# A change to a kernel

A Trainium2 kernel in raw Bass. Each change is traced through the code before it is run; then its result is given, and at the end why.

## The inputs

The reference program's inputs, by name, type and shape:

~~~text
L0_attn_x: float32 [16, 256, 128]
L0_attn_W_qkv: float32 [384, 128]
L0_attn_W_out: float32 [128, 128]
L0_ffn_centroids: float32 [16, 128]
L0_ffn_expert_biases: float32 [16]
L0_ffn_Wr: float32 [16, 128, 128]
L0_ffn_br: float32 [16, 128]
L0_ffn_Ws: float32 [2, 128, 128]
L0_ffn_bs: float32 [2, 128]
L1_attn_ln_gamma: float32 [128]
L1_attn_ln_beta: float32 [128]
L1_attn_w_qkv: float32 [128, 3072]
L1_attn_w_out: float32 [1024, 128]
L1_ffn_w1_w: float32 [512, 128]
L1_ffn_w1_s: float32 [512]
L1_ffn_w2_w: float32 [512, 128]
L1_ffn_w2_s: float32 [512]
L1_ffn_h1_w: float32 [512, 512]
L1_ffn_h1_s: float32 [512]
L1_ffn_h2_w: float32 [512, 512]
L1_ffn_h2_s: float32 [512]
L1_ffn_w3_w: float32 [128, 512]
L1_ffn_w3_s: float32 [128]
~~~

## The kernel

This version passes the check below. Parts that the changes do not touch are left out, as marked.

~~~python
import concourse.bass as bass
from concourse import mybir
from contextlib import ExitStack
def block_kernel(nc, x, w, const, out):
    F32 = mybir.dt.float32
    F32R = mybir.dt.float32r
    U32 = mybir.dt.uint32
    ALU = mybir.AluOpType
    ACT = mybir.ActivationFunctionType
    AX = mybir.AxisListType
    P = 128
    SEQS, LEN, E = x.shape
    T = LEN // P
# ... lines 14 to 16 left out
    EXPERTS, PER_BANK = 16, 4
    UNITS_B = T * EXPERTS // PER_BANK
    HEADS, D = 16, 64
    PAIRS = HEADS // 2
    INNER = HEADS * D
    BLK = 512
    BLOCKS = 3 * INNER // BLK
    HALF = D // 2
    QUAD = P // HALF
    QUADS = HEADS // QUAD
    HID_T = 512 // P
    LAYERS = 4
    CHUNKS = 4
    CHUNK = SEQS * T // CHUNKS
    LA, MOE, SA, FFN = range(LAYERS)
    ctx = ExitStack()
    with ctx:
        def sb(name, shape, dt=F32):
            return ctx.enter_context(nc.sbuf_tensor(name, shape, dt))
        def sem(name):
            return ctx.enter_context(nc.semaphore(name))
# ... lines 38 to 53 left out
        iota = sb("iota", [P, EXPERTS])
        own = sb("own", [P, EXPERTS])
# ... lines 56 to 60 left out
        centT = sb("centT", [P, EXPERTS])
        ix8 = sb("ix8", [P, T, 8], U32)
        ebias = sb("ebias", [P, EXPERTS])
# ... lines 64 to 71 left out
        wF = sb("wF", [P, (2 + 2 * HID_T) * HID_T * P])
        w1T, w2T = wF[:, 0:HID_T * P], wF[:, HID_T * P:2 * HID_T * P]
        h1T, h2T = (wF[:, (2 + k * HID_T) * HID_T * P:(2 + (k + 1) * HID_T) * HID_T * P]
# ... lines 75 to 80 left out
        first_set, second_set, third_set = ExitStack(), ExitStack(), ExitStack()
        def carver(work, size):
            top = [0]
            def carve(*shape):
                n = 1
                for s in shape:
                    n *= s
                a = work[:, top[0]:top[0] + n]
                top[0] += n
                assert top[0] <= size
                names = "abcde"[:len(shape)]
                if len(shape) > 1:
                    a = a.rearrange(f"p ({' '.join(names)}) -> p {' '.join(names)}",
# ... lines 94 to 100 stand in the diff
        gT = first_set.enter_context(nc.sbuf_tensor("gT", [P, 2, LEN], F32R))
# ... lines 102 to 113 stand in the diff
        sx_hi = second_set.enter_context(nc.sbuf_tensor("sx_hi", [P, 2, LEN], F32R))
        sx_lo = second_set.enter_context(nc.sbuf_tensor("sx_lo", [P, 2, LEN], F32R))
        second_set.close()
        THIRD = 2 * 2 * 2 * LEN + 3 * HID_T * LEN + 2 * T * E
        work3 = third_set.enter_context(nc.sbuf_tensor("work3", [P, THIRD], F32))
        def pair(name, *shape):
            return [third_set.enter_context(nc.sbuf_tensor(f"{name}_{part}", [P, *shape], F32R))
                    for part in ("hi", "lo")]
        h2S = pair("h2", HID_T, HID_T * P)
        hS, f1S = pair("fh", HID_T, LEN), pair("ff", HID_T, LEN)
        third_set.enter_context(nc.sbuf_tensor("gap", [P, SECOND - THIRD - 2 * (HID_T * HID_T * P + 2 * HID_T * LEN)],
                                               F32))
        w1S, w2S = pair("w1", HID_T * P), pair("w2", HID_T * P)
        h1S, xS = pair("h1", HID_T, HID_T * P), pair("fx", LEN)
# ... lines 128 to 133 left out
        bank = [ctx.enter_context(nc.psum_tensor(f"bank{b}", [P, BLK], F32)) for b in range(8)]
# ... lines 135 to 144 left out
        x_ready = [sem(f"x_ready{l}") for l in (LA, MOE)]
        a_qk, a_v = sem("a_qk"), sem("a_v")
        y_ready = [sem(f"y_ready{l}") for l in range(LAYERS)]
# ... lines 148 to 165 left out
        def i_is(i, *ns):
            return isinstance(i, int) and i in ns
        class Chain:
            def __init__(self, eng, s, per_step):
                self.eng, self.s, self.n = eng, s, per_step
            def begin(self, i):
                self.i, self.k = i, 0
            def mark(self, ins):
                ins.then_inc(self.s, 1)
                self.k += 1
            def need(self, back=0):
                self.eng.wait_ge(self.s, reached(self.i * self.n + self.k - back))
            def need_apart(self):
                wait_apart(self.eng, self.s, self.i * self.n + self.k, s_x[0], 16)
            def end(self):
                assert self.k == self.n, (self.k, self.n)
# ... lines 182 to 199 left out
        def norm_vector(dve, r, ch, y_of, y_count=1, fine=False):
            def stats(src):
                for t in range(T):
                    ch.mark(nc.vector.bn_stats(stat[:, t, :], src(t)))
            def aggregate(i, p):
                ch.need_apart()
# ... lines 206 to 208 left out
            def post_stats(i, p):
                dve.wait_ge(y_ready[r - 1], (i + 1) * y_count)
                stats(lambda t: y_of(p)[:, t, :])
            def post_apply(i, p):
                dve.wait_ge(n_rstd[r], i * ROUNDS[r] + 1)
                dve.wait_ge(n_x[r], reached(i))
                for t in range(T):
                    ins = nc.vector.tensor_scalar(yn[:, t, :], y_of(p)[:, t, :], mv[:, t, 0:1],
                                                  rstd[:, t:t + 1], ALU.subtract, ALU.mult)
                ins.then_inc(n_yn[r], 1)
            def pre_stats(k):
                def piece(i, p):
# ... lines 221 to 223 left out
                    else:
                        ch.need()
# ... lines 226 to 232 left out
            def pre_apply(k):
                final = k == PRE[r] - 1
                def piece(i, p):
# ... lines 236 to 238 left out
                    for t in range(T):
                        src = tile_of(X, i, t).rearrange("p a e -> p (a e)") if k == 0 else xa[:, t, :]
                        ins = nc.vector.tensor_scalar((xn if final else xa)[:, t, :], src, mv[:, t, 0:1],
                                                      rstd[:, t:t + 1], ALU.subtract, ALU.mult)
                        if not final:
                            ch.mark(ins)
# ... lines 245 to 253 left out
        def rstd_pool(pool, r, i, k):
            wait_apart(pool, n_stats[r], i * ROUNDS[r] + k + 1, s_nhalf, 1)
            nc.gpsimd.tensor_scalar(ve[:, :], mv[:, :, 1], EPS, None, ALU.add).then_inc(p_chain[r], 1)
            pool.wait_ge(p_chain[r], i * ROUNDS[r] + k + 1)
            nc.gpsimd.tensor_tensor(rstd[:, :], ve[:, :], nhalf[:, 0:T], ALU.pow).then_inc(n_rstd[r], 1)
# ... lines 259 to 262 left out
        def norm_pool(pool, r, i, k):
            rstd_pool(pool, r, i, k)
# ... lines 265 to 286 left out
        carve = carver(la_work, LA_WORK)
# ... lines 288 to 315 left out
        def la_qk_tensor(pe, i, p):
            pe.wait_ge(x_ready[LA], i + 1)
# ... lines 318 to 321 left out
        def la_v_tensor(pe, i, p):
            pe.wait_ge(x_ready[LA], i + 1)
# ... lines 324 to 328 left out
        def la_feat_vector(dve, i, p, part):
            if part == 0:
# ... lines 331 to 366 left out
        def la_mask_vector(dve, i, g, t):
            u = 2 * g + t
            tri4 = tri[:, :].rearrange("p (o l) -> p o l", o=1).to_broadcast([P, LA_PER_GROUP, P])
            dve.wait_ge(a_s, UNITS_A * i + u + 1)
            dve.wait_ge(a_nd, reached(G4 * i + g - 1))
            nc.vector.tensor_tensor(at[:, u % 4, :, :], SC[u % 4][:, :].rearrange("p (j l) -> p j l", j=LA_PER_GROUP),
                                    tri4, ALU.mult).then_inc(a_m, 1)
# ... lines 374 to 385 left out
        def la_state_vector(dve, i):
            dve.wait_ge(a_sg, i + 1)
            dve.wait_ge(a_nd, reached(G4 * i))
            nc.vector.tensor_tensor(state, STB, sm[:, :, :].rearrange("p h c -> p (h c)"), ALU.mult)\
# ... lines 390 to 406 left out
        def la_divide_vector(dve, i):
# ... lines 408 to 413 left out
            nc.vector.tensor_tensor(
                o.rearrange("p t (h c) -> p (t h) c", c=LA_D), NH[:, :, 0:LA_D],
                rden.rearrange("p (h c) -> p h c", c=1).to_broadcast([P, T * LA_HEADS, LA_D]), ALU.mult)\
# ... lines 417 to 425 left out
        def la_turn_scalar(act, i):
            act.wait_ge(a_ot, i + 1)
            act.wait_ge(y_ready[LA], reached(i))
            nc.scalar.activation(oT, TB[:, 0:LEN], ACT.Copy).then_inc(a_oT, 1)
        def la_out_tensor(pe, i):
# ... lines 431 to 434 left out
            ins.then_inc(y_ready[LA], 1)
# ... lines 436 to 453 left out
        def first_apply_vector(dve, c):
# ... lines 455 to 457 left out
            for k in range(CHUNK):
                ins = nc.vector.tensor_scalar(zxn[:, c % 2, k, :], X[:, c * CHUNK + k, :],
                                              zmv[:, c % 2, k, 0:1], zrstd[:, c % 2, k:k + 1],
                                              ALU.subtract, ALU.mult)
# ... lines 462 to 483 left out
            ins.then_inc(z_xnT, 1)
        LA_LAG = 2
        carve = carver(moe_work, MOE_WORK)
        zr = carve(T, EXPERTS)
        t8 = carve(T, 8)
        ixf = carve(T, 2)
        nm = carve(T)
        ez = carve(T, EXPERTS)
        zs = carve(T)
# ... lines 493 to 499 stand in the diff
        XPAIRS = EXPERTS // 2
        RB, XB, YB_M = bank[1], bank[2:6], bank[6:8]
        DVE_PAIRS, FAR = 3 * XPAIRS // 4, 3
        def moe_y(p):
            return YB_M[p][:, 0:T * E].rearrange("p (t e) -> p t e", t=T)
        def pairs_done(i, k):
            return DVE_PAIRS * i + 3 * (k // 4) + k % 4 + 1
        def far_done(i, k):
            return 2 * i + k // 4 + 1
# ... lines 509 to 511 left out
        y_ready[MOE] = b_main
        def moe_router_tensor(pe, i, p):
            pe.wait_ge(x_ready[MOE], i + 1)
            pe.wait_ge(b_lo, reached(i))
            for t in range(T):
                ins = nc.tensor.matmul(RB[:, t * EXPERTS:(t + 1) * EXPERTS], xT[:, p, t * P:(t + 1) * P],
                                       centT[:, :], start=True, stop=True)
            ins.then_inc(b_z, 1)
        def moe_gates_tensor(pe, i, p):
            pe.wait_ge(b_g, i + 1)
# ... lines 522 to 528 stand in the diff
                dve.wait_ge(b_z, i + 1)
                bias = ebias[:, :].rearrange("p (o e) -> p o e", o=1).to_broadcast([P, T, EXPERTS])
                dve.wait_ge(b_e, reached(i))
                ch.mark(nc.vector.tensor_tensor(zr, RB[:, 0:T * EXPERTS].rearrange("p (t e) -> p t e", t=T),
                                                bias, ALU.add))
            elif part == 1:
                ch.need_apart()
                for t in range(T):
                    ch.mark(nc.vector.max(t8[:, t, :], zr[:, t, :]))
            elif part == 2:
                ch.need_apart()
                nc.vector.tensor_scalar(nm, t8[:, :, 0], -1.0, None, ALU.mult).then_inc(b_nm, 1)
                for t in range(T):
                    ch.mark(nc.vector.max_index(ix8[:, t, :], t8[:, t, :], zr[:, t, :]))
# ... lines 543 to 565 stand in the diff
        def moe_router_scalar(act, i, p):
            act.wait_ge(b_nm, i + 1)
            act.wait_ge(b_g, reached(i))
            for t in range(T):
                nc.scalar.activation(ez[:, t, :], zr[:, t, :], ACT.Exp, bias=nm[:, t:t + 1],
                                     accum_out=zs[:, t:t + 1])
            for t in range(T):
                ins = nc.scalar.activation(e2[:, t, :], t8[:, t, 0:2], ACT.Exp, bias=nm[:, t:t + 1])
            ins.then_inc(b_e, 1)
        def moe_gates_scalar(act, i, p):
            act.wait_ge(b_gt, i + 1)
            act.wait_ge(b_gk, reached(XPAIRS * (i - 1)))
            act.wait_ge(b_sh, reached(i - 1))
            nc.scalar.activation(gT[:, p, :], RB[:, 256:256 + LEN], ACT.Copy).then_inc(b_gs, 1)
# ... lines 580 to 583 left out
        def moe_spread_tensor(pe, i, p, k):
            if k == 0:
                pe.wait_ge(b_lo, i + 1)
            if k % 4 == FAR:
                pe.wait_ge(b_ge, reached(far_done(i, k) - 1))
            else:
                pe.wait_ge(b_xg, reached(pairs_done(i, k) - 3))
            for e in range(2):
                ins = nc.tensor.matmul(XB[k % 4][:, e * LEN:(e + 1) * LEN], sel[:, 2 * k + e, :], gT[:, p, :],
                                       start=True, stop=True)
            ins.then_inc(b_gk, 1)
        def moe_scaled_vector(dve, i, k):
            dve.wait_ge(b_main, reached(XPAIRS * i + k - 3))
            wait_apart(dve, b_gk, XPAIRS * i + k + 1, s_x[0], 16)
            x2 = seq_cols(XnT, i).rearrange("p (o l) -> p o l", o=1).to_broadcast([P, 2, LEN])
            nc.vector.tensor_tensor(xg[:, k % 4, :].rearrange("p (o l) -> p o l", o=2),
                                    XB[k % 4][:, :].rearrange("p (o l) -> p o l", o=2), x2, ALU.mult)\
# ... lines 601 to 605 left out
        def moe_far_pool(pool, i, k):
            pool.wait_ge(b_main, reached(XPAIRS * i + k - 3))
            wait_apart(pool, b_ge, far_done(i, k), s_nhalf, 1)
            x2 = seq_cols(XnT, i).rearrange("p (o l) -> p o l", o=1).to_broadcast([P, 2, LEN])
            nc.gpsimd.tensor_tensor(xg[:, k % 4, :].rearrange("p (o l) -> p o l", o=2),
                                    gs.rearrange("p (o l) -> p o l", o=2), x2, ALU.mult).then_inc(b_xgp, 1)
# ... lines 612 to 618 left out
                ins = nc.tensor.matmul(moe_y(p)[:, t, :], gT[:, p, tokens], br_hi[:, :], start=False, stop=False)
            ins.then_inc(b_sh, 1)
        def moe_pair_tensor(pe, i, p, k):
            if k % 4 == FAR:
                pe.wait_ge(b_xgp, far_done(i, k))
            else:
                pe.wait_ge(b_xg, pairs_done(i, k))
            for e in range(2):
                for t in range(T):
                    x_ = xg[:, k % 4, e * LEN + t * P:e * LEN + (t + 1) * P]
# ... lines 629 to 638 stand in the diff
        oTs = carve(2, PAIRS, LEN)
        assert MOE_END <= 3 * QUAD * T * LEN + 2 * PAIRS * LEN
        nmax = carve(HEADS, T)
        psum_ = carve(HEADS, T)
        prec = carve(HEADS, T)
        V = carve(2, T, INNER)
        QT = carve(2, QUADS, 2 * LEN)
        KT = carve(2, QUADS, 2 * LEN)
        rc = carve(2, BLK)
        rs_ = carve(2, BLK)
        SB_, PB, VB, OB = bank[1:5], bank[5:7], bank[7], bank[0]
        UB_ = {"q": SB_[0], "k": SB_[1], "v": VB}
        c_s, c_max, c_exp, c_rec, c_pn, c_pna, c_t, c_pta, c_ptv, c_v, c_oe, c_y = (
            sem(n) for n in ("c_s", "c_max", "c_exp", "c_rec", "c_pn", "c_pna", "c_t", "c_pta", "c_ptv", "c_v", "c_oe", "c_y"))
# ... lines 653 to 663 left out
        def sa_weights_pool(pool, part):
            for b in range(BLOCKS):
                c = slice(b * BLK, (b + 1) * BLK)
                if part == 0:
# ... lines 668 to 689 left out
        def sa_unit_tensor(pe, i, p, a, kind, bank_):
            if a == 0 and kind == KINDS[0]:
                pe.wait_ge(c_x, i + 1)
            if kind == "v":
                t, b = a // 2, a % 2
                tokens, columns = slice(t * P, (t + 1) * P), slice(2 * INNER + b * BLK, 2 * INNER + (b + 1) * BLK)
                ins = split_product(bank_[:, :], (sx_hi[:, p, tokens], sx_lo[:, p, tokens]),
                                    (w_hi[:, columns], w_lo[:, columns]), True, True)
            else:
                for s in range(2):
                    c0 = "qk".index(kind) * INNER + (2 * a + s) * P
# ... lines 701 to 703 left out
        def sa_rope_vector(dve, i, a, kind, bank_, part):
            ru = 2 * a + "qk".index(kind)
            src = bank_[:, :].rearrange("p (s l) -> p s l", s=2)
            if part == 0:
                dve.wait_ge(c_junit, units_done(i, a, kind))
                dve.wait_ge(c_rope, reached(i * ROPES + ru - 1))
                table = rope_cos[:, :].rearrange("p (o l) -> p o l", o=1).to_broadcast([P, 2, LEN])
# ... lines 711 to 714 left out
            if kind == "q":
                ins = nc.vector.scalar_tensor_tensor(dst, src, D ** -0.5, table, ALU.mult, ALU.mult)
            else:
                ins = nc.vector.tensor_tensor(dst, src, table, ALU.mult)
            if part == 1:
# ... lines 720 to 729 left out
        def sa_scores_tensor(pe, i, p, a):
            n = i * QUADS + a
            pe.wait_ge(c_rope, ropes_done(i, a, "k"))
            pe.wait_ge(c_exp, QUAD * n)
            for t in range(T):
                for s in range(2):
                    for j in range(QUAD):
# ... lines 737 to 742 left out
        def sa_max_vector(dve, i, a, j):
            n = i * QUADS + a
            dve.wait_ge(c_s, QUAD * n + j + 1)
            nc.vector.tensor_reduce(nmax[:, QUAD * a + j, :], SB_[j][:, :].rearrange("p (t k) -> p t k", t=T),
                                    AX.X, ALU.max, negate=True).then_inc(c_max, 1)
        def sa_exp_scalar(act, i, a, j):
            n, h = i * QUADS + a, QUAD * a + j
            act.wait_ge(c_max, QUAD * n + j + 1)
            act.wait_ge(c_t, reached(QUAD * (n - 2) + j + 1))
# ... lines 752 to 755 left out
        def sa_rec_vector(dve, i, a, k):
            n, h = i * QUADS + a, QUAD * a + 2 * k
            dve.wait_ge(c_exp, QUAD * n + 2 * k + 2)
            nc.vector.reciprocal(prec[:, h:h + 2, :], psum_[:, h:h + 2, :]).then_inc(c_rec, 1)
        def sa_norm_pool(pool, i, a, j):
            n, h = i * QUADS + a, QUAD * a + j
            wait_apart(pool, c_rec, 2 * n + j // 2 + 1, s_nhalf, 1)
            parts = prec[:, h, :].rearrange("p (t o) -> p t o", o=1).to_broadcast([P, T, LEN])
            nc.gpsimd.tensor_tensor(pr[:, a % 2, j, :, :], pr[:, a % 2, j, :, :], parts, ALU.mult).then_inc(c_pn, 1)
        def sa_norm_scalar(act, i, a, j):
            n, h = i * QUADS + a, QUAD * a + j
            act.wait_ge(c_rec, 2 * n + j // 2 + 1)
            for t in range(T):
                ins = nc.scalar.activation(pr[:, a % 2, j, t, :], pr[:, a % 2, j, t, :], ACT.Copy,
                                           scale=prec[:, h, t:t + 1])
# ... lines 771 to 777 stand in the diff
                pe.wait_ge(c_pta, 2 * n + j - 1)
            for kt in range(T):
                for t in range(T):
                    ins = nc.tensor.transpose(PB[j % 2][:, kt * LEN + t * P:kt * LEN + (t + 1) * P],
                                              pr[:, a % 2, j, t, kt * P:(kt + 1) * P], ident[:, :])
            ins.then_inc(c_t, 1)
        def sa_turn_scalar(act, i, a, j):
            n = i * QUADS + a
            act.wait_ge(c_t, QUAD * n + j + 1)
            act.wait_ge(c_v, reached(2 * (n - 1) + 1))
            nc.scalar.activation(pT[:, j, :, :], PB[j % 2][:, :].rearrange("p (t q) -> p t q", t=T), ACT.Copy)\
                .then_inc(c_pta, 1)
        def sa_turn_vector(dve, i, a, j):
            n = i * QUADS + a
            dve.wait_ge(c_t, QUAD * n + j + 1)
# ... lines 793 to 795 left out
        def sa_pv_tensor(pe, i, p, a, k):
# ... lines 797 to 802 left out
            for kt in range(T):
                for e in range(2):
                    h = QUAD * a + 2 * k + e
# ... lines 806 to 818 left out
        def sa_out_scalar(act, i, t, bank_):
# ... lines 820 to 822 left out
            nc.scalar.activation(ysb[:, t, :], bank_[:, 0:E], ACT.Copy).then_inc(y_ready[SA], 1)
# ... lines 824 to 835 left out
        carve = carver(work3, THIRD)
# ... lines 837 to 846 left out
        d_whi, d_w, d_xhi, d_x, d_hhi, d_hs, d_fhi, d_fs = (
            sem(n) for n in ("d_whi", "d_w", "d_xhi", "d_x", "d_hhi", "d_hs", "d_fhi", "d_fs"))
        ffn_weights = [(w1T, w1S[0][:, :], w1S[1][:, :]), (w2T, w2S[0][:, :], w2S[1][:, :])]
        for full, parts in ((h1T, h1S), (h2T, h2S)):
            ffn_weights += [(full[:, k, :], parts[0][:, k, :], parts[1][:, k, :]) for k in range(HID_T)]
        def ffn_weights_scalar(act, pieces):
            for k in pieces:
                nc.scalar.activation(ffn_weights[k][1], ffn_weights[k][0], ACT.Copy).then_inc(d_whi, 1)
        def ffn_weights_vector(dve, pieces):
            for k in pieces:
# ... lines 857 to 870 stand in the diff
            wait_apart(pool, d_square, i + 1, s_nhalf, 1)
            nc.gpsimd.tensor_tensor(cube[:, p, :], cube[:, p, :], part, ALU.mult).then_inc(d_cube, 1)
            wait_apart(pool, d_cube, i + 1, s_nhalf, 1)
            nc.gpsimd.tensor_tensor(cube[:, p, :], cube[:, p, :], part, ALU.subtract).then_inc(d_excess, 1)
        def ffn_excess_scalar(act, i, p):
            row = excess[:, bass.ds(i, 1)] if not isinstance(i, int) else excess[:, i:i + 1]
            act.wait_ge(d_excess, i + 1)
            nc.scalar.activation(cube[:, p, :], cube[:, p, :], ACT.Abs, accum_out=row).then_inc(d_checked, 1)
        def ffn_row_vector(dve):
# ... lines 880 to 886 left out
        def ffn_ternary_vector(dve):
            dve.wait_ge(d_count, 1)
            nc.vector.tensor_scalar(ternary[:, :], VB[0:1, 0:1], 0.0, None, ALU.is_equal)\
# ... lines 890 to 923 left out
        def ffn_in_vector(dve, i):
            for m in range(2):
                dve.wait_ge(d_tanh, 2 * i + m + 1)
                dve.wait_ge(d_h, reached(2 * (i - 1) + m + 1))
                nc.vector.scalar_tensor_tensor(gg[:, m, :, :].rearrange("p k l -> p (k l)"),
                                               tg[:, m, :, :].rearrange("p k l -> p (k l)"), 1.0, GB[m][:, :],
                                               ALU.add, ALU.mult).then_inc(d_gg, 1)
# ... lines 931 to 933 left out
                for k in range(2):
                    ob = 2 * m + k
                    ins = nc.vector.scalar_tensor_tensor(hT[:, ob, :], UB[m][:, k * LEN:(k + 1) * LEN],
                                                         s12[:, ob:ob + 1], gg[:, m, k, :], ALU.mult, ALU.mult)
# ... lines 938 to 952 left out
        def ffn_out_tensor(pe, i):
            pe.wait_ge(d_a2, 2 * (i + 1))
            pe.wait_ge(y_ready[FFN], reached(i))
# ... lines 956 to 962 left out
        def ffn_out_vector(dve, i, p):
            dve.wait_ge(d_y, i + 1)
            nc.vector.tensor_tensor(yf[:, p, :, :], Yt,
                                    s3[:, :].rearrange("p (o e) -> p o e", o=1).to_broadcast([P, T, E]), ALU.mult)\
                .then_inc(y_ready[FFN], 1)
        block = ctx.enter_context(nc.Block())
        @block.sync
        def _(sp):
            xv = x.rearrange("b (t p) e -> p (b t) e", p=P)
            ov = out.rearrange("b (t p) e -> p (b t) e", p=P)
            for c in range(CHUNKS):
                part = slice(c * CHUNK, (c + 1) * CHUNK)
                sp.dma_start(X[:, part, :], xv[:, part, :]).then_inc(s_x[c], 16)
                if c == 0:
                    sp.dma_start(ident[:, :], const["ident"]).then_inc(s_ident, 16)
            for name, dst in (("tri", tri), ("hm", hm), ("gm", gm), ("sm", sm), ("iota", iota),
                              ("own", own), ("rope_cos", rope_cos), ("rope_sin", rope_sin)):
                sp.dma_start(dst[:], const[name]).then_inc(s_const, 16)
            sp.dma_start(la_qkv[:, :], w["L0_attn_W_qkv"]).then_inc(s_w[LA], 16)
            sp.dma_start(la_out[:, :], w["L0_attn_W_out"]).then_inc(s_w[LA], 16)
            sp.wait_ge(s_brz, 1)
            for dst, src in ((br[0:EXPERTS, :], w["L0_ffn_br"]), (br[32:32 + EXPERTS, :], w["L0_ffn_br"]),
                             (br[64:66, :], w["L0_ffn_bs"])):
                sp.dma_start(dst, src).then_inc(s_br, 16)
            for dst, src in ((centT[:, :], w["L0_ffn_centroids"]), (WrT[:, :], w["L0_ffn_Wr"]),
                             (WsT[:, :, :], w["L0_ffn_Ws"]),
                             (ebias[:, :], w["L0_ffn_expert_biases"].to_broadcast([P, EXPERTS]))):
# ... lines 990 to 994 left out
            for dst, src in ((w1T, w["L1_ffn_w1_w"]), (w2T, w["L1_ffn_w2_w"]),
# ... lines 996 to 999 left out
                             (s3[:, :], w["L1_ffn_w3_s"].to_broadcast([P, E]))):
# ... lines 1001 to 1006 left out
        def _(pool):
# ... lines 1008 to 1013 left out
            pool_xT(pool, LA, 0, 0)
            pool_xT(pool, LA, 1, 1)
            def la_step(i, p):
                if not i_is(i, 0, 1):
                    norm_pool(pool, 1, i - LA_LAG, 0)
                if i_is(i, 0):
                    pool.wait_ge(z_xnT, CHUNKS)
                if not i_is(i, SEQS - 2, SEQS - 1):
                    pool_xT(pool, LA, i + 2, p)
# ... lines 1023 to 1025 left out
                if i_is(i, 2):
                    nc.gpsimd.memset(gp.rearrange("p a t e -> p (a t e)"), 0.0).then_inc(s_gp, 1)
                    pool.wait_ge(s_gp, 1)
                    nc.gpsimd.memset(gp[:, :, :, 64:66], 0.5).then_inc(s_gp, 1)
                    pool.wait_ge(s_const, 16 * 8)
                    nc.gpsimd.tensor_copy(sel[:, :, :], own[:, :].rearrange("p (e o) -> p e o", o=1)
                                          .to_broadcast([P, EXPERTS, P])).then_inc(s_sel, 1)
                    pool.wait_ge(s_br, 16 * 3)
                    nc.gpsimd.tensor_copy(br_hi[:, :], br[:, :]).then_inc(s_brhi, 1)
                    pool.wait_ge(s_brhi, 1)
# ... lines 1036 to 1042 stand in the diff
                for k in range(ROUNDS[1]):
                    norm_pool(pool, 1, i, k)
            pool.wait_ge(n_xnT[1], SEQS)
            moe_far_pool(pool, 0, FAR)
            def moe_step(i, p):
                lag = not i_is(i, 0)
                if lag:
                    rstd_pool(pool, 2, i - 1, 0)
                if not i_is(i, SEQS - 2, SEQS - 1):
# ... lines 1052 to 1064 stand in the diff
            for a, kind in FIRST_UNITS:
                if kind == "v":
                    continue
                sa_rope_pool(pool, 0, 0, a, kind)
                if (a, kind) in SA_FIRST_ROUNDS:
                    norm_pool(pool, 2, SEQS - 1, SA_FIRST_ROUNDS.index((a, kind)))
            def sa_step(i, p):
                more = not (i_is(i, SEQS - 1))
                for a in range(QUADS):
                    two = behind(i, 2)
                    if a == 0 and two is not None:
                        rstd_pool(pool, 3, two, 0)
                    if a == 1 and two is not None:
                        residual_pool(pool, 3, two)
                    if a == 2 and two is not None:
# ... lines 1080 to 1087 stand in the diff
                        sa_rope_pool(pool, i + 1, 1 - p, a, "k")
            over_sequences(pool, sa_step, 4)
            for i in (SEQS - 2, SEQS - 1):
                for k in range(ROUNDS[3]):
                    norm_pool(pool, 3, i, k)
            def ffn_step(i, p):
                if not (i_is(i, 0)):
                    norm_pool(pool, 4, i - 1, 0)
            over_sequences(pool, ffn_step)
            norm_pool(pool, 4, SEQS - 1, 0)
        @block.vector
        def _(dve):
            chains = [Chain(dve, v_chain[r], n) for r, n in enumerate(
                (norm_marks(0), norm_marks(1), norm_marks(2), norm_marks(3), norm_marks(4)))]
            def run_piece(r, pieces, k, i, p):
                ch = chains[r]
                if k == 0:
                    ch.begin(i)
                ch.i = i
                pieces[k](i, p)
                if k == len(pieces) - 1:
                    ch.end()
# ... lines 1110 to 1116 left out
            for part in range(2):
                la_feat_vector(dve, 0, 0, part)
            n1 = norm_vector(dve, 1, chains[1], lambda p: Yt)
            def la_step(i, p):
                more, live = not i_is(i, SEQS - 1, SEQS), not i_is(i, SEQS)
                for g in range(LA_GROUPS):
# ... lines 1123 to 1128 left out
                    if g == 1 and more:
                        la_feat_vector(dve, i + 1, 1 - p, 0)
                    if not i_is(i, 0, 1):
                        run_piece(1, n1, g, i - LA_LAG, p)
                    if live:
                        la_mask_vector(dve, i, g, 1)
                    if g == 2 and more:
                        la_feat_vector(dve, i + 1, 1 - p, 1)
            over_sequences(dve, la_step, 4)
            rch = Chain(dve, b_rch, MOE_ROUTER_MARKS)
            rch.begin(0)
            dve.wait_ge(s_gp, 2)
            for part in range(MOE_EXP_PART):
                moe_router_vector(dve, rch, 0, 0, part)
            dve.wait_ge(s_w[MOE], 16 * 4)
            nc.vector.tensor_tensor(Wsh[:, :], WsT[:, 0, :], WsT[:, 1, :], ALU.add).then_inc(s_wsh, 1)
            dve.wait_ge(s_wsh, 1)
            dve.wait_ge(s_ident, 16)
            nc.vector.scalar_tensor_tensor(Wsh[:, :], Wsh[:, :], 0.5, ident[:, :], ALU.mult, ALU.add).then_inc(s_wsh, 1)
            la_step(SEQS, 0)
            for part in range(MOE_EXP_PART, MOE_ROUTER_PARTS):
                moe_router_vector(dve, rch, 0, 0, part)
            rch.end()
            for k in range(len(n1)):
                run_piece(1, n1, k, SEQS - 1, 1)
# ... lines 1154 to 1167 stand in the diff
                    if what == "low" and not i_is(i, SEQS - 1):
                        moe_low_vector(dve, i + 1, 1 - p)
                    if what == "next" and not i_is(i, SEQS - 1):
                        moe_scaled_vector(dve, i + 1, part)
            over_sequences(dve, moe_step)
            for a, kind in FIRST_UNITS:
                if kind == "v":
                    continue
                for part in range(2):
                    sa_rope_vector(dve, 0, a, kind, first_bank(a, kind), part)
# ... lines 1178 to 1183 left out
            def sa_step(i, p):
                for a in range(QUADS):
                    last = before(i, p, a)
                    more = not i_is(i, SEQS - 1)
                    for j in range(QUAD):
# ... lines 1189 to 1193 left out
                    if more:
                        sa_rope_vector(dve, i + 1, a, "q", UB_["q"], 0)
                    sa_rec_vector(dve, i, a, 1)
                    if more:
                        sa_rope_vector(dve, i + 1, a, "q", UB_["q"], 1)
                        for part in range(2):
                            sa_rope_vector(dve, i + 1, a, "k", UB_["k"], part)
                    elif a in EARLY_SLOTS:
# ... lines 1202 to 1211 left out
            nc.vector.tensor_scalar(s1h[:, :], fs[:, 0, :], 0.5, None, ALU.mult).then_inc(s_fs, 1)
            dve.wait_ge(s_fs, 1)
            nc.vector.tensor_tensor(s12[:, :], s1h[:, :], fs[:, 1, :], ALU.mult).then_inc(s_fs, 1)
# ... lines 1215 to 1225 left out
            def ffn_step(i, p):
                more, behind = not i_is(i, SEQS - 1), not i_is(i, 0)
                if more:
# ... lines 1229 to 1234 left out
                if more:
# ... lines 1236 to 1245 left out
        def _(act):
# ... lines 1247 to 1253 left out
            def la_step(i, p):
                more = not i_is(i, SEQS - 1, SEQS)
                if more:
                    la_exp_scalar(act, i + 1)
                    la_v_scalar(act, i + 1, 1 - p)
                if not i_is(i, 0):
                    la_turn_scalar(act, i - 1)
                if more:
                    la_blocks_scalar(act, i + 1, 1 - p)
                if not i_is(i, 0, 1):
# ... lines 1264 to 1269 stand in the diff
            moe_gates_scalar(act, 0, 0)
# ... lines 1271 to 1288 stand in the diff
            for a in range(QUADS):
                sa_v_scalar(act, 0, 0, a, first_bank(a, "v"))
            norm_scalar(act, 2, SEQS - 1)
            def sa_step(i, p):
                for a in range(QUADS):
# ... lines 1294 to 1305 stand in the diff
                        sa_pv_scalar(act, *last)
                    if not i_is(i, SEQS - 1):
                        sa_v_scalar(act, i + 1, 1 - p, a, UB_["v"])
                    elif a in EARLY_SLOTS:
                        if a == 0:
                            act.wait_ge(s_w[FFN], 16 * 7)
                            act.wait_ge(c_junit, SEQS * UNITS_S)
                        ffn_weights_scalar(act, EARLY_SLOTS[a])
            over_sequences(act, sa_step, 4)
            sa_pv_scalar(act, SEQS - 1, 1, QUADS - 1)
# ... lines 1316 to 1340 left out
        def _(pe):
# ... lines 1342 to 1345 left out
            pe.wait_ge(s_w[LA], 32)
# ... lines 1347 to 1349 left out
            def la_step(i, p):
                more, live = not i_is(i, SEQS - 1, SEQS), not i_is(i, SEQS)
                for g in range(LA_GROUPS):
# ... lines 1353 to 1363 left out
                    if g == 0 and more:
                        la_qk_tensor(pe, i + 1, 1 - p)
                    if g == 1 and more:
# ... lines 1367 to 1369 left out
                if more:
                    la_ktok_tensor(pe, i + 1, 1 - p)
                if not i_is(i, 0, 1):
                    pe.wait_ge(a_oT, reached(i - 1))
                    norm_tensor(pe, 1, i - LA_LAG, TB)
# ... lines 1375 to 1377 left out
            moe_router_tensor(pe, 0, 0)
            la_step(SEQS, 0)
            moe_gates_tensor(pe, 0, 0)
            norm_tensor(pe, 1, SEQS - 1, TB)
            pe.wait_ge(n_xnT[1], SEQS)
            pe.wait_ge(a_m, UNITS_A * SEQS)
            pe.wait_ge(a_o, SEQS)
            pe.wait_ge(n_yn[1], SEQS)
            pe.wait_ge(s_wsh, 2)
            pe.wait_ge(s_sel, 1)
# ... lines 1388 to 1409 stand in the diff
            for a, kind in FIRST_UNITS:
                sa_first_wait(pe, a, kind)
                for p in range(2):
                    if first_bank(a, kind) is YB_M[p]:
                        pe.wait_ge(n_yn[2], SEQS - 1 + p)
                sa_unit_tensor(pe, 0, 0, a, kind, first_bank(a, kind))
            norm_tensor(pe, 2, SEQS - 1)
            pe.wait_ge(c_jv, ROPES)
            pe.wait_ge(c_js, VS)
            pe.wait_ge(n_xnT[2], SEQS)
            def sa_step(i, p):
                for a in range(QUADS):
                    n = i * QUADS + a
                    last = before(i, p, a)
                    more = not i_is(i, SEQS - 1)
                    pe.wait_ge(c_jv, ROPES * (i + 1) + 2 * a if more else ROPES * SEQS)
# ... lines 1426 to 1429 left out
                    if more:
                        pe.wait_ge(c_js, VS * (i + 1) + a)
                        sa_unit_tensor(pe, i + 1, 1 - p, a, "v", UB_["v"])
                    if more:
                        pe.wait_ge(c_exp, QUAD * n + 1)
                        sa_unit_tensor(pe, i + 1, 1 - p, a, "q", UB_["q"])
                        pe.wait_ge(c_exp, QUAD * n + 2)
# ... lines 1437 to 1440 left out
                    if a in SA_Y_SLOTS and not i_is(i, 0):
                        pe.wait_ge(c_exp, QUAD * n + 3)
                        sa_out_tensor(pe, i - 1, 1 - p, SA_Y_SLOTS.index(a), YB)
                    if a == SA_NT_SLOT and behind(i, 2) is not None:
                        pe.wait_ge(c_exp, QUAD * n + 3)
# ... lines 1446 to 1448 left out
                    if a in SA_Y_SLOTS and not i_is(i, 0):
                        pe.wait_ge(y_ready[SA], T * (i - 1) + SA_Y_SLOTS.index(a) + 1)
# ... lines 1451 to 1457 left out
            pe.wait_ge(c_exp, QUAD * QUADS * SEQS)
# ... lines 1459 to 1464 left out
            pe.wait_ge(y_ready[SA], T * SEQS)
# ... lines 1466 to 1491 left out
_WEIGHTS = {
# ... lines 1493 to 1496 left out
    "L0_ffn_Wr": lambda a: a.transpose(2, 0, 1).reshape(a.shape[2], -1),
# ... lines 1498 to 1516 left out
def _constants(np):
# ... lines 1518 to 1526 left out
    c["iota"] = np.broadcast_to(np.arange(16, dtype=f)[None], (128, 16))
# ... lines 1528 to 1535 left out
def kernel(**inputs):
# ... lines 1537 to 1542 left out
    def given(name, a):
        a = np.ascontiguousarray(a)
        arrays[f"in_{name}"] = a
        return nc.dram_tensor(f"in_{name}", a.shape, mb.dt.from_np(a.dtype), kind="ExternalInput").ap()
# ... lines 1547 to 1551 left out
    shape = inputs["L0_attn_x"].shape
    out = nc.dram_tensor("out_0", shape, mb.dt.float32, kind="ExternalOutput").ap()
# ... lines 1554 to 1556 left out
~~~

## The check

Each version is built for the chip and then run in the instruction-level simulator with its race detector on. The run must end, and the outputs must be finite and agree with the reference within bounds. A version can fail by a data race, a semaphore race, a deadlock, NaN or inf, wrong values, a read of memory that it has not written, or a refusal by the build. The simulator fills memory that was never written with NaN and refuses most reads of bytes that still belong to an earlier tile.

## Change 1, to the kernel above

~~~diff
--- before.py
+++ after.py
@@ -94,7 +94,7 @@
                                     **{c: s for c, s in zip(names, shape)})
                 return a
             return carve
-        MOE_WORK, LA_WORK = 4200, 11900
+        MOE_WORK, LA_WORK = 3400, 11900
         WrT = first_set.enter_context(nc.sbuf_tensor("WrT", [P, EXPERTS * E], F32))
         moe_work = first_set.enter_context(nc.sbuf_tensor("moe_work", [P, MOE_WORK], F32))
         sel = first_set.enter_context(nc.sbuf_tensor("sel", [P, EXPERTS, P], F32R))
@@ -102,12 +102,14 @@
         br_hi = first_set.enter_context(nc.sbuf_tensor("br_hi", [P, E], F32R))
         br_lo = first_set.enter_context(nc.sbuf_tensor("br_lo", [P, E], F32R))
         la_work = first_set.enter_context(nc.sbuf_tensor("la_work", [P, LA_WORK], F32))
+        CHECK = wF.shape[1] // SEQS
+        cube = first_set.enter_context(nc.sbuf_tensor("cube", [P, 2, CHECK], F32))
         w_qkv = first_set.enter_context(nc.sbuf_tensor("w_qkv", [P, 3 * INNER], F32))
         first_set.close()
         SECOND = (2 * (2 * PAIRS * LEN + T * INNER) + 3 * QUAD * T * LEN + 2 * PAIRS * LEN + 4 * BLK
                   + 3 * HEADS * T)
         MOE_END = EXPERTS * E + MOE_WORK + EXPERTS * P + 2 * LEN + 2 * E
-        assert SECOND >= MOE_END + LA_WORK + 3 * INNER
+        assert SECOND >= MOE_END + LA_WORK + 2 * CHECK + 3 * INNER
         work2 = second_set.enter_context(nc.sbuf_tensor("work2", [P, SECOND], F32))
         w_hi = second_set.enter_context(nc.sbuf_tensor("w_hi", [P, 3 * INNER], F32R))
         w_lo = second_set.enter_context(nc.sbuf_tensor("w_lo", [P, 3 * INNER], F32R))
@@ -493,7 +495,7 @@
         e2 = carve(T, 2)
         rz = carve(T)
         g2 = carve(T, 2)
-        oh = carve(2, T, EXPERTS)
+        oh = carve(T, 2, EXPERTS)
         gp = carve(2, T, P)
         xg = carve(4, 2 * LEN)
         gs = carve(2 * LEN)
@@ -522,7 +524,7 @@
             for t in range(T):
                 ins = nc.tensor.transpose(RB[:, 256 + t * P:256 + (t + 1) * P], gp[:, p, t, :], ident[:, :])
             ins.then_inc(b_gt, 1)
-        MOE_ROUTER_MARKS, MOE_ROUTER_PARTS = 13, 8
+        MOE_ROUTER_MARKS, MOE_ROUTER_PARTS = 10, 8
         MOE_EXP_PART = 4
         def moe_router_vector(dve, ch, i, p, part):
             if part == 0:
@@ -543,23 +545,25 @@
             elif part == 3:
                 ch.need()
                 ch.mark(nc.vector.tensor_copy(ixf, ix8[:, :, 0:2]))
+                ch.need()
+                every = iota[:, :].rearrange("p (t k e) -> p t k e", t=1, k=1).to_broadcast([P, T, 2, EXPERTS])
+                ch.mark(nc.vector.tensor_tensor(
+                    oh, every, ixf.rearrange("p t (k e) -> p t k e", e=1).to_broadcast([P, T, 2, EXPERTS]), ALU.is_equal))
             elif part == 4:
                 dve.wait_ge(b_e, i + 1)
                 ch.mark(nc.vector.reciprocal(rz, zs))
             elif part == 5:
                 ch.need()
-                for t in range(T):
-                    ch.mark(nc.vector.tensor_scalar(g2[:, t, :], e2[:, t, :], rz[:, t:t + 1], None, ALU.mult))
+                ch.mark(nc.vector.tensor_tensor(g2, e2, rz.rearrange("p (t k) -> p t k", k=1).to_broadcast([P, T, 2]),
+                                                ALU.mult))
             elif part == 6:
                 ch.need()
-                for t in range(T):
-                    for k in range(2):
-                        ch.mark(nc.vector.tensor_scalar(oh[:, k, t, :], iota[:, :], ixf[:, t, k:k + 1],
-                                                        g2[:, t, k:k + 1], ALU.is_equal, ALU.mult))
+                ch.mark(nc.vector.tensor_tensor(
+                    oh, oh, g2.rearrange("p t (k e) -> p t k e", e=1).to_broadcast([P, T, 2, EXPERTS]), ALU.mult))
             else:
                 ch.need()
                 dve.wait_ge(b_gt, reached(i - 1))
-                one, two = (oh[:, k, :, :].rearrange("p t (o e) -> p t o e", o=1).to_broadcast([P, T, 2, EXPERTS])
+                one, two = (oh[:, :, k, :].rearrange("p t (o e) -> p t o e", o=1).to_broadcast([P, T, 2, EXPERTS])
                             for k in range(2))
                 nc.vector.tensor_tensor(gp[:, p, :, 0:64].rearrange("p t (o e) -> p t o e", o=2)[:, :, :, 0:EXPERTS],
                                         one, two, ALU.add).then_inc(b_g, 1)
@@ -629,10 +633,10 @@
                     ins = nc.tensor.matmul(moe_y(p)[:, t, :], x_, WrT[:, (2 * k + e) * E:(2 * k + e + 1) * E],
                                            start=False, stop=(k == XPAIRS - 1 and e == 1 and t == T - 1))
             ins.then_inc(b_main, 1)
-        MOE_ORDER = (("norm", 0), ("norm", 1), ("pair", 4), ("router", 0), ("pair", 5), ("router", 1), ("norm", 2),
-                     ("pair", 6), ("router", 2), ("router", 3), ("norm", 3), ("norm", 4), ("router", 4), ("router", 5),
-                     ("router", 6), ("router", 7), ("norm", 5), ("norm", 6), ("norm", 7), ("low", 0), ("next", 0),
-                     ("norm", 8), ("next", 1), ("next", 2))
+        MOE_ORDER = (("norm", 0), ("norm", 1), ("pair", 4), ("late", 4), ("late", 5), ("late", 6), ("late", 7), ("pair", 5),
+                     ("norm", 2), ("pair", 6), ("norm", 3), ("norm", 4), ("low", 0), ("norm", 5), ("next", 0),
+                     ("early", 0), ("norm", 6), ("norm", 7), ("early", 1), ("next", 1), ("early", 2), ("norm", 8),
+                     ("early", 3), ("next", 2))
         carve = carver(work2, SECOND)
         pr = carve(2, QUAD, T, LEN)
         pT = carve(QUAD, T, LEN)
@@ -771,7 +775,7 @@
             ins.then_inc(c_pna, 1)
         def sa_turn_tensor(pe, i, a, j):
             n = i * QUADS + a
-            pe.wait_ge(c_pn if j < 2 else c_pna, 2 * n + j % 2 + 1)
+            pe.wait_ge(c_pn if j == 0 else c_pna, n + 1 if j == 0 else (QUAD - 1) * n + j)
             if j < 2:
                 pe.wait_ge(c_ptv, reached(2 * (n - 1) + j + 1))
             else:
@@ -857,14 +861,11 @@
                 full, hi, lo = ffn_weights[k]
                 dve.wait_ge(d_whi, k + 1)
                 nc.vector.tensor_tensor(lo, full, hi, ALU.subtract).then_inc(d_w, 1)
-        CHECK = wF.shape[1] // SEQS
-        cube = work2[:, MOE_END:MOE_END + 2 * CHECK].rearrange("p (a c) -> p a c", a=2)
         d_square, d_cube, d_excess, d_checked, d_row, d_count, d_ternary = (
             sem(n) for n in ("d_square", "d_cube", "d_excess", "d_checked", "d_row", "d_count", "d_ternary"))
         def ffn_excess_pool(pool, i, p):
             if i_is(i, 0):
                 pool.wait_ge(s_w[FFN], 16 * 7)
-                pool.wait_ge(y_ready[LA], SEQS)
             part = wF[:, bass.ds(i * CHECK, CHECK)] if not isinstance(i, int) else wF[:, i * CHECK:(i + 1) * CHECK]
             wait_apart(pool, d_checked, reached(i - 1), s_nhalf, 1)
             nc.gpsimd.tensor_tensor(cube[:, p, :], part, part, ALU.mult).then_inc(d_square, 1)
@@ -1036,7 +1037,10 @@
                     nc.gpsimd.tensor_tensor(br_lo[:, :], br[:, :], br_hi[:, :], ALU.subtract).then_inc(s_brlo, 1)
                 if not i_is(i, 0, 1):
                     norm_pool(pool, 1, i - LA_LAG, 1)
+                    ffn_excess_pool(pool, i - LA_LAG, p)
             over_sequences(pool, la_step, 4)
+            for i in range(SEQS - LA_LAG, SEQS):
+                ffn_excess_pool(pool, i, i % 2)
             pool_xT(pool, MOE, 0, 0)
             pool_xT(pool, MOE, 1, 1)
             for i in range(SEQS - LA_LAG, SEQS):
@@ -1052,13 +1056,12 @@
                     pool_xT(pool, MOE, i + 2, p)
                 if lag:
                     residual_pool(pool, 2, i - 1)
+                    rstd_pool(pool, 2, i - 1, 1)
                 moe_far_pool(pool, i, 4 + FAR)
                 if lag:
-                    rstd_pool(pool, 2, i - 1, 1)
                     rstd_pool(pool, 2, i - 1, 2)
                 if not i_is(i, SEQS - 1):
                     moe_far_pool(pool, i + 1, FAR)
-                ffn_excess_pool(pool, i, p)
             over_sequences(pool, moe_step)
             sa_input_pool(pool, 0, 0)
             sa_input_pool(pool, 1, 1)
@@ -1080,8 +1083,7 @@
                         rstd_pool(pool, 3, two, 1)
                     if a == SA_INPUT_SLOT and not i_is(i, SEQS - 2, SEQS - 1):
                         sa_input_pool(pool, i + 2, p)
-                    for j in range(2):
-                        sa_norm_pool(pool, i, a, j)
+                    sa_norm_pool(pool, i, a, 0)
                     if more:
                         sa_rope_pool(pool, i + 1, 1 - p, a, "q")
                     if more:
@@ -1154,14 +1156,21 @@
             moe_low_vector(dve, 0, 0)
             for k in range(FAR):
                 moe_scaled_vector(dve, 0, k)
+            rch.begin(1)
+            for part in range(MOE_EXP_PART):
+                moe_router_vector(dve, rch, 1, 1, part)
             n2 = norm_vector(dve, 2, chains[2], moe_y, XPAIRS, fine=True)
             def moe_step(i, p):
                 for what, part in MOE_ORDER:
                     if what == "norm" and not i_is(i, 0):
                         run_piece(2, n2, part, i - 1, 1 - p)
-                    if what == "router" and not i_is(i, SEQS - 1):
+                    if what == "early" and not i_is(i, SEQS - 2, SEQS - 1):
                         if part == 0:
-                            rch.begin(i + 1)
+                            rch.begin(i + 2)
+                        rch.i = i + 2
+                        moe_router_vector(dve, rch, i + 2, p, part)
+                    if what == "late" and not i_is(i, SEQS - 1):
+                        rch.i = i + 1
                         moe_router_vector(dve, rch, i + 1, 1 - p, part)
                     if what == "pair":
                         moe_scaled_vector(dve, i, part)
@@ -1264,6 +1273,8 @@
                     norm_scalar(act, 1, i - LA_LAG, TB[:, 0:LEN])
                 if more:
                     la_ktok_scalar(act, i + 1)
+                if not i_is(i, 0, 1, 2):
+                    ffn_excess_scalar(act, i - LA_LAG - 1, 1 - p)
             over_sequences(act, la_step, 4)
             moe_router_scalar(act, 0, 0)
             la_step(SEQS, 0)
@@ -1271,18 +1282,20 @@
             norm_scalar(act, 1, SEQS - 1, TB[:, 0:LEN])
             act.wait_ge(s_w[SA], 16 * 4)
             moe_far_scalar(act, 0, FAR)
+            moe_router_scalar(act, 1, 1)
+            for i in range(SEQS - 2, SEQS):
+                ffn_excess_scalar(act, i, i % 2)
             def moe_step(i, p):
                 more = not i_is(i, SEQS - 1, SEQS)
-                if not i_is(i, 0):
-                    ffn_excess_scalar(act, i - 1, 1 - p)
                 if not i_is(i, 0, 1):
                     norm_scalar(act, 2, i - 2)
                 if more:
-                    moe_router_scalar(act, i + 1, 1 - p)
+                    moe_gates_scalar(act, i + 1, 1 - p)
                 if not i_is(i, SEQS):
                     moe_far_scalar(act, i, 4 + FAR)
+                if not i_is(i, SEQS - 2, SEQS - 1, SEQS):
+                    moe_router_scalar(act, i + 2, p)
                 if more:
-                    moe_gates_scalar(act, i + 1, 1 - p)
                     moe_far_scalar(act, i + 1, FAR)
             over_sequences(act, moe_step, 4)
             moe_step(SEQS, 0)
@@ -1294,12 +1307,12 @@
                     last = before(i, p, a)
                     for j in range(QUAD):
                         sa_exp_scalar(act, i, a, j)
+                    for j in range(1, 4):
+                        sa_norm_scalar(act, i, a, j)
                     if a in SA_Y_SLOTS and not i_is(i, 0):
                         sa_out_scalar(act, i - 1, SA_Y_SLOTS.index(a), YB)
                     if a == SA_NT_SLOT and behind(i, 2) is not None:
                         norm_scalar(act, 3, i - 2, YB[:, 0:LEN])
-                    for j in range(2, 4):
-                        sa_norm_scalar(act, i, a, j)
                     for j in range(2):
                         sa_turn_scalar(act, i, a, j)
                     if last:
@@ -1388,22 +1401,22 @@
             pe.wait_ge(s_brlo, 1)
             for k in range(4):
                 moe_spread_tensor(pe, 0, 0, k)
+            moe_router_tensor(pe, 1, 1)
             def moe_step(i, p):
                 more = not i_is(i, SEQS - 1)
-                if more:
-                    moe_router_tensor(pe, i + 1, 1 - p)
                 moe_shared_tensor(pe, i, p)
                 for k in range(XPAIRS):
                     moe_pair_tensor(pe, i, p, k)
                     if k < 4:
                         moe_spread_tensor(pe, i, p, k + 4)
+                    elif more:
+                        moe_spread_tensor(pe, i + 1, 1 - p, k - 4)
                     if k == 0 and not i_is(i, 0, 1):
                         norm_tensor(pe, 2, i - 2)
-                    if k == 5 and more:
+                    if k == 2 and more:
                         moe_gates_tensor(pe, i + 1, 1 - p)
-                    if k >= 6 and more:
-                        for k2 in range(2):
-                            moe_spread_tensor(pe, i + 1, 1 - p, 2 * (k - 6) + k2)
+                    if k == 4 and not i_is(i, SEQS - 2, SEQS - 1):
+                        moe_router_tensor(pe, i + 2, p)
             over_sequences(pe, moe_step, 4)
             norm_tensor(pe, 2, SEQS - 2)
             pe.wait_ge(c_w, BLOCKS)
~~~

### Trace

**Step 1. Diff in order.**
- `MOE_WORK` 4200 → 3400.
- `cube` becomes a tensor between `la_work` and `w_qkv`; the `SECOND` assertion grows by `2 * CHECK`.
- `oh` is `(T, 2, EXPERTS)`; marks 13 → 10; parts 3, 5, 6 and 7 use broadcast `tensor_tensor`.
- `MOE_ORDER` splits the router into "late" (i+1) and "early" (i+2).
- `sa_turn_tensor` waits on new `c_pn`/`c_pna` counts; Pool normalises j=0, ScalarE j=1..3.
- The old `cube` view and the wait on `y_ready[LA]` go.
- `ffn_excess_pool` moves from the MOE loop into the LA loop, with two trailing calls before `pool_xT(pool, MOE, 0, 0)`.
- Pool's MOE step moves one `rstd_pool` ahead of `moe_far_pool`.
- `ffn_excess_scalar` moves into ScalarE's LA step; the MOE router on ScalarE and TensorE runs one sequence further ahead.

**Step 2. Space.** `RB[:, 256:256 + LEN]` in a 512-column bank and the two-column layouts fit T=2, LEN=256; `ident` added to `Wsh` gives E=128. The `moe_work` carve: 32+16+4+2+32+2+4+2+4+64 = 162, plus `gp` 512, `xg` 2048, `gs` 512 = 3234. That is below 3400. `MOE_END` = 2048+3400+2048+512+256 = 8264. `SECOND` = 12288+6144+4096+2048+96 = 24672. The new sum is 8264+11900+2·CHECK+3072 = 23236+2·CHECK, with CHECK = 5120/SEQS. It holds for SEQS of 8 or more.

**Step 3. What does `cube` alias now?** It starts at about 8264+11900 = 20164. In `work2`, `KT` spans 18528 to 22624, so `cube` lies under `KT`. The first `KT` writes follow the whole MOE loop, and ScalarE performs its last `cube` access before its MOE loop, whose results feed the others. The old wait on `y_ready[LA]` protected `la_work` bytes at the old address; the new address is outside `la_work`. `sel` moves to 5448..7496 and now overlaps `pT` (4096..6144). `pT` is written only after `c_t`, an increment by TensorE behind its last `sel` matmul.

**Step 4. Router marks and shapes.** Part 0 gives 1, part 1 gives 2, part 2 gives 2, part 3 gives 2, parts 4, 5 and 6 give 1 each: 10. `iota` viewed `p t k e` with t=k=1 broadcasts to [P,2,2,16]; `ixf` and `g2` broadcast along e; `oh` matches. `(iota == index) * gate` is preserved. In part 3, `ch.need()` separates the copy to `ixf` from the comparison, so the same-engine read-after-write has its semaphore.

**Step 5. Does running the router ahead overwrite live small tiles?** Early part 0 for i+2 waits `b_e` ≥ i+2, so the exponentials of i+1 have read `zr`, `t8`, `nm`. ScalarE writes `e2`, `zs` for i+2 after `b_g` ≥ i+2, incremented by late part 7 of i+1. `ixf` and `oh` for i+2 are written on VectorE after late 7 of i+1, and `ch` waits stand between. TensorE's `moe_router_tensor(i+2)` waits `b_lo` ≥ i+2; the body of `moe_low_vector` is left out, so its link to the read of RB columns 256.. stays undecided.

**Step 6. Softmax counts in SA.** For n=0: j=0 needs `c_pn` 1; j=1,2,3 need `c_pna` 1,2,3. For n=1: `c_pn` 2; `c_pna` 4,5,6. ScalarE emits three per n in order j=1,2,3. The counts match.

**Step 7. `excess` in the LA loop, first trips.** Pool at LA i=2 runs index 0, at i=3 index 1. ScalarE at i=3 runs index 0 with `1 - p` = 0, the matching half. Pool at i=4 writes index 2 and waits `d_checked` ≥ reached(1) = 1, which index 0 supplies from ScalarE's step 3. A middle trip: Pool step i waits for index i−4, done in ScalarE step i−1. No cycle shows there. The move also makes Pool wait for `s_w[FFN]` during LA; the SP lines before those DMAs are partly left out.

**Step 8. Last trips.** Take SEQS = S. Inside ScalarE's loop the last step is S−1, running index S−4, so `d_checked` reaches S−3. ScalarE's order after it is:
`moe_router_scalar(act, 0, 0)`
`la_step(SEQS, 0)`
then `ffn_excess_scalar` for S−2 and S−1. Index S−3 runs in `la_step(SEQS, 0)`, parity `1 - p` = 1, correct for even S. Coverage is complete, but its position matters.

**Step 9. Pool at the same place.** The loop ends with index S−3. Then `for i in range(SEQS - LA_LAG, SEQS): ffn_excess_pool(pool, i, i % 2)`. Index S−2 waits `d_checked` ≥ S−3: satisfied. Index S−1 executes `wait_apart(pool, d_checked, reached(i - 1), ...)`, that is `d_checked` ≥ S−2. Only index S−3 on ScalarE can supply it, inside `la_step(SEQS, 0)`.

**Step 10. Can ScalarE get there?** It must first pass `moe_router_scalar(act, 0, 0)`: `act.wait_ge(b_nm, 1)`. `b_nm` is incremented by VectorE in router part 2 of sequence 0, behind part 0's `dve.wait_ge(b_z, 1)`. `b_z` comes from `moe_router_tensor(pe, 0, 0)`, which starts with `pe.wait_ge(x_ready[MOE], 1)`. Pool's `pool_xT(pool, MOE, 0, 0)` stands after the two trailing `ffn_excess_pool` calls.

**Step 11. Could another engine raise `x_ready[MOE]`?** The increment line of `pool_xT` is left out. `x_ready` exists only for LA and MOE, the two layers for which `pool_xT(pool, layer, ...)` is called; SA has `sa_input_pool` and `c_x`. The router reads `xT[:, p, ...]`, the buffer the helper is named for. No printed line on another engine increments it. The cycle is Pool (`d_checked` S−2) → ScalarE (`b_nm` 1) → VectorE (`b_z` 1) → TensorE (`x_ready[MOE]` 1) → Pool. Before the change, `pool_xT` for MOE ran with no excess work ahead of it, so the cycle is new.

**Step 12. Does any slack break it?** The engines' queues cannot help: the Trainium skill's PSUM page calls the ScalarE, VectorE and GpSimd queues strict FIFO, so ScalarE does not take `la_step(SEQS, 0)` ahead of the router's wait. Two `cube` halves give room for two indices only, and index S−1 is one too many.

**Step 13. Weighing.** Space, shapes, marks and SA counts close. The cycle at the LA/MOE boundary occurs on every schedule, given that `pool_xT` raises `x_ready[MOE]`. The run is forecast to stop there, before any output is written.

Verdict before the run: it deadlocks (chance of passing: 9 in 100).

### Result

The version deadlocked.

~~~text
DeadlockException: Deadlock detected!
simulate(): machine quiescent with 6 timeline(s) still parked — deadlock:
  Core 0: ACT waits for DVE, DVE waits for PE, PE waits for PL, PL waits for ACT.
  The program has branches, so an instruction said to be still to come may never run.
  Core 0: ACT is stuck at I-4610 (EventSemaphore, just before kernel.py:574): b_nm (Sem192) is 0 and must be >= 1. DVE I-1954 (TensorScalarPtr, kernel.py:542) would add 1, but comes 6 instructions after I-1946, where DVE is stuck; 5 more instructions would add to it.
  Core 0: DVE is stuck at I-1946 (EventSemaphore, just before kernel.py:534): b_z (Sem191) is 0 and must be >= 1. PE I-7265 (Matmult, kernel.py:519) would add 1, but comes 2 instructions after I-7263, where PE is stuck; 7 more instructions would add to it.
  Core 0: PE is stuck at I-7263 (EventSemaphore, just before kernel.py:519): x_ready1 (Sem123) is 0 and must be >= 1. PL I-397 (TensorCopy, kernel.py:288) would add 1, but comes 6 instructions after I-387, where PL is stuck; 5 more instructions would add to it.
  Core 0: PL is stuck at I-387 (TensorTensor, kernel.py:871): d_checked (Sem245) is 13 and must be >= 14. ACT I-4621 (Activation, kernel.py:879) would add 1, but comes 8 instructions after I-4610, where ACT is stuck; 2 more instructions would add to it.
  Core 0: SP is stuck at I-12402 (FusedRegOps, just before kernel.py:1005): n_x4 (Sem145) is 0 and must be >= 1. PL I-1199 (TensorTensor, kernel.py:264) would add 1, but comes 395 instructions after I-387, where PL is stuck; 5 more instructions would add to it.
~~~

## Trying a fix

Steps 9 to 11 found this cycle. With SEQS 16, `d_checked` at 13 of 14 is step 9's wait for index 15; `b_nm`, `b_z` and `x_ready1` are steps 10 and 11. A repair must run `pool_xT` and `norm_pool` of sequence 14 first, since `norm_scalar` precedes `ffn_excess_scalar`.

~~~diff
--- before.py
+++ after.py
@@ -1040,6 +1040,4 @@
                     ffn_excess_pool(pool, i - LA_LAG, p)
             over_sequences(pool, la_step, 4)
-            for i in range(SEQS - LA_LAG, SEQS):
-                ffn_excess_pool(pool, i, i % 2)
             pool_xT(pool, MOE, 0, 0)
             pool_xT(pool, MOE, 1, 1)
@@ -1047,4 +1045,5 @@
                 for k in range(ROUNDS[1]):
                     norm_pool(pool, 1, i, k)
+                ffn_excess_pool(pool, i, i % 2)
             pool.wait_ge(n_xnT[1], SEQS)
             moe_far_pool(pool, 0, FAR)
~~~

Pool now raises `x_ready[MOE]` and finishes the norms of 14 and 15 before index 15 waits. ScalarE can then pass the router and `norm_scalar` in `la_step(SEQS, 0)` and supply `d_checked` 14. Index order, `cube` halves and totals stay the same. The remaining risk is a fault that the deadlock hid in the reordered MOE loop or in left-out uses of `c_pn` and `c_pna`; the printed counts favour a pass. Chance of passing: 77 in 100.

The patched version passed the check.

The run confirms that the ring is gone and that the deadlock hid no second fault that the check finds; the patched version was not run on a chip. The patch cures the fault, and Pool's last two `ffn_excess_pool` calls no longer precede the two `pool_xT` calls for MOE. After `pool.wait_ge(n_xnT[1], SEQS)` would be another place (not run). "A repair must" is too strict: ScalarE could instead check index 13 ahead of `moe_router_scalar(act, 0, 0)`, since Pool writes that index inside its LA loop (not run). In the cause, "of sequence 14" fits `norm_pool` alone: the `pool_xT` calls take 0 and 1. Needing `norm_pool` first is likely, as `norm_scalar`'s body is left out.

## Why change 1 failed

The rule comes from the code and the message: no engine passes its own wait, and each missing increment lies behind another engine's wait. Before the change, `ffn_excess_pool` stood at the end of Pool's MOE step and `ffn_excess_scalar` opened ScalarE's, behind the boundary between the loops. The Trainium skill's PSUM page calls the ScalarE, VectorE and GpSimd queues strict FIFO and has TensorE's matmuls start in program order, so a chip would hang too (not run).

The trace in hindsight. The forecast was right. Step 9 decided it by setting the wait of index S−1 against index S−3 on ScalarE; steps 10 and 11 closed the ring. With 16 sequences the count needed is 14 and the missing index is 13; the count reached, 13, covers indices 0 to 12.

Recounted, these hold: 3234 words carved, `MOE_END` 8264, `SECOND` 24672, 10 router marks.

Step 11 inferred the increment of `x_ready[MOE]` from names, because the body of `pool_xT` is left out; the message settles it with Pool's TensorCopy at kernel.py:288. Step 5 left open the link through `moe_low_vector`, also unprinted; the deadlock came before that code. The patched version keeps those lines and passes, so the check finds no race there, though the link itself stays unprinted.

To carry over. When work with a cross-engine handshake moves to another phase, run the boundary between loops by hand: for each trailing call, find which engine raises its count and what that engine must first pass. A two-slot buffer stalls its producer on the third unchecked index.
